# A change to a kernel

A Trainium2 kernel in Tile. Each change is traced through the code before it is run; then its result is given, and at the end why.

## The inputs

The reference program's inputs, by name, type and shape:

~~~text
x: float32 [8, 512, 256]
cond_1024: float32 [8, 256]
L0_cond_router_w: float32 [8, 256]
L0_cond_router_t_w: float32 [8, 256]
L0_cond_router_bias: float32 [8]
L0_cond_sw1: float32 [512, 256]
L0_cond_sw3: float32 [512, 256]
L0_cond_sw2: float32 [256, 512]
L0_cond_rw1: float32 [8, 128, 256]
L0_cond_rw2: float32 [8, 256, 128]
L1_cond_W1: float32 [256, 256]
L1_cond_b1: float32 [256]
L1_cond_W2: float32 [256, 256]
L1_cond_b2: float32 [256]
L2_cond_base_up: float32 [256, 256]
L2_cond_base_down: float32 [256, 256]
L2_cond_ln_gamma: float32 [256]
L2_cond_ln_beta: float32 [256]
L2_cond_W1: float32 [256, 256]
L2_cond_bias1: float32 [256]
L2_cond_W2: float32 [256, 8192]
L2_cond_bias2: float32 [8192]
L3_cond_Wxz: float32 [256, 256]
L3_cond_bxz: float32 [256]
L3_cond_Whz: float32 [256, 256]
L3_cond_bhz: float32 [256]
L3_cond_Wxr: float32 [256, 256]
L3_cond_bxr: float32 [256]
L3_cond_Whr: float32 [256, 256]
L3_cond_bhr: float32 [256]
L3_cond_Wxh: float32 [256, 256]
L3_cond_bxh: float32 [256]
L3_cond_Whh: float32 [256, 256]
L3_cond_bhh: float32 [256]
L3_cond_Whq: float32 [256, 256]
L3_cond_bhq: float32 [256]
~~~

## The kernel

This version passes the check below.

~~~python
from contextlib import ExitStack
import concourse.bass as bass
import concourse.tile as tile
from concourse import mybir
from concourse.bass import ts
from concourse.masks import make_identity
from concourse._compat import with_exitstack
F32 = mybir.dt.float32
AF = mybir.ActivationFunctionType
ALU = mybir.AluOpType
AX = mybir.AxisListType
PSUM = bass.MemoryType.PSUM
DRAM = bass.MemoryType.DRAM
P = 128
B, T, C = 8, 512, 256
KC = C // P
E = 8
HS = 512
HC = HS // P
R = 8
BR = B * R
WS = 32
NW = T // WS
NT = B * WS
H2 = NT // P
UNITS = 72
BEFORE = 32
TC = 16
NTC = T // TC
NQ = 4
FQ = C // NQ
GS = 4
NG = TC // GS
TO = 64
HELD = 12
EPS_GATE = 1e-09
EPS_LN = 1e-05
THIRD = 1.0 / 3.0
RSQRT2 = 0.7071067811865476
V_B1, V_B2, V_GAMMA, V_BETA, V_BIAS1 = 0, 1, 2, 3, 4
V_HQ = 5
A_L1W1, A_L1W2, A_DOWN, A_UP, A_L2W1 = 0, 1, 2, 3, 4
W_A1, W_B1, W_A2, W_B2 = 0, 1, 2, 3
STEP = 2.56
LAST = 462
MARGIN = 0.2
TAKES = {"PE": 0.65, "ACT": 0.45, "DVE": 0.4, "POOL": 0.8, "SP": 4.0}
class Ring:
    def __init__(self, pool, tag, shape, bufs):
        self.pool, self.tag, self.shape = pool, tag, shape
        self.held = [None] * bufs
        self.made = 0
    def free_at(self):
        last = self.held[self.made % len(self.held)]
        if last is None:
            return -1.0e9
        if any(u.done is None for u in last.users):
            return None
        return max(u.done for u in last.users)
    def take(self, lazy):
        self.held[self.made % len(self.held)] = lazy
        self.made += 1
        return self.pool.tile(
            self.shape, F32, name=f"{self.tag}_{self.made}", tag=self.tag
        )
class Lazy:
    def __init__(self, ring):
        self.ring, self.tile, self.users = ring, None, []
    def get(self):
        if self.tile is None:
            self.tile = self.ring.take(self)
        return self.tile
class Job:
    def __init__(self, eng, fn, deps, lazies, takes=None):
        self.eng, self.fn, self.lazies = eng, fn, lazies
        self.deps = [d for d in deps if d is not None]
        self.takes = TAKES[eng] if takes is None else takes
        self.done = None
        for z in lazies:
            z.users.append(self)
    def ready(self, now):
        for d in self.deps:
            if d.done is None:
                return False
            if d.eng != self.eng and d.done + MARGIN > now:
                return False
        for z in self.lazies:
            if z.tile is None:
                at = z.ring.free_at()
                if at is None or at + MARGIN > now:
                    return False
        return True
    def emit(self, now):
        self.done = now + self.takes
        return self.fn()
class Jobs:
    def __init__(self):
        self.queues = {e: [] for e in TAKES}
        self.urgent = {e: [] for e in TAKES}
        self.last = {e: [] for e in TAKES}
    def add(self, eng, fn, deps=(), lazies=(), takes=None, queue=None):
        job = Job(eng, fn, list(deps), list(lazies), takes)
        (self.queues if queue is None else queue)[eng].append(job)
        return job
    def ready(self, eng, now):
        qs = (self.urgent[eng], self.queues[eng])
        return sum(j.ready(now) for q in qs for j in q[:40])
    def fill(self, eng, now, most, ahead=40, then=None):
        n = 0
        while n < most:
            for q in (self.urgent[eng], self.queues[eng], self.last[eng]):
                job = next((j for j in q[:ahead] if j.ready(now)), None)
                if job is not None:
                    break
            else:
                return n
            q.remove(job)
            made = job.emit(now)
            if then is not None:
                then(made)
            now += job.takes
            n += 1
        return n
    def left(self, eng):
        return len(self.queues[eng]) + len(self.urgent[eng])
    def drain(self, now=0.0, leave=0):
        while any(q for d in (self.queues, self.urgent, self.last) for q in d.values()):
            for eng, most in (("SP", 9), ("PE", 2), ("ACT", 2), ("DVE", 3), ("POOL", 3)):
                self.fill(eng, now, most)
            now += 1.0
            if leave and self.left("PE") <= leave:
                break
@with_exitstack
def cond_resid_kernel(
    ctx: ExitStack,
    tc: tile.TileContext,
    xT: bass.AP,
    condT: bass.AP,
    sw13: bass.AP,
    sw2: bass.AP,
    rw1: bass.AP,
    rw2: bass.AP,
    router: bass.AP,
    router_bias: bass.AP,
    sq_a: bass.AP,
    sq_b: bass.AP,
    vecs: bass.AP,
    bias_rows: bass.AP,
    w2: bass.AP,
    bias2: bass.AP,
    outT: bass.AP,
):
    nc = tc.nc
    tt = nc.vector.tensor_tensor
    stt = nc.vector.scalar_tensor_tensor
    def after(later, *earlier):
        for e in earlier:
            tc.add_manual_dep(
                later.ins,
                e.ins.name,
                mybir.DependencyInfo(
                    mybir.DependencyClass.Sync, mybir.DependencyReason.DATA
                ),
                reason="order of transfers and of shared ports",
            )
    def implied(later, *earlier):
        for e in earlier:
            tc.declare_no_dep(later.ins, e.ins, reason="through another engine")
    const = ctx.enter_context(tc.tile_pool(name="const", bufs=1))
    dram = ctx.enter_context(tc.tile_pool(name="dram", bufs=1, space=DRAM))
    cond = const.tile([P, KC, B], F32, name="cond")
    nc.sync.dma_start(out=cond, in_=condT)
    rout = const.tile([P, 2, KC, E], F32, name="rout")
    nc.sync.dma_start(out=rout, in_=router)
    vec = const.tile([P, 6, KC], F32, name="vec")
    nc.sync.dma_start(out=vec, in_=vecs)
    rbias = const.tile([P, E], F32, name="rbias")
    nc.sync.dma_start(out=rbias, in_=router_bias.broadcast_to([P, E]))
    wsq_a = const.tile([P, KC, 5, C], F32, name="wsq_a")
    nc.gpsimd.dma_start(
        out=wsq_a.rearrange("p k n o -> p k (n o)"),
        in_=sq_a.rearrange("(k p) o -> p k o", p=P),
    )
    xw, xg = [], []
    xs, outs_ = [
        a.rearrange("(k p) (b t) -> p k b t", p=P, t=T) for a in (xT, outT)
    ]
    def load_x(n):
        t0 = len(xw) * WS
        t = const.tile([P, KC, B, n * WS], F32, name=f"x{len(xg)}")
        xg.append((t0, t))
        made = [
            nc.sync.dma_start(out=t[:, k], in_=xs[:, k, :, t0 : t0 + n * WS])
            for k in range(KC)
        ]
        xw.extend(t[:, :, :, ts(i, WS)] for i in range(n))
        return made
    sw13_sb = const.tile([P, 2, KC, HS], F32, name="sw13_sb")
    sw2_sb = const.tile([P, HC, C], F32, name="sw2_sb")
    rw1_sb = const.tile([P, KC, E, P], F32, name="rw1_sb")
    rw2_sb = const.tile([P, E, C], F32, name="rw2_sb")
    first_x = load_x(2)
    for g in range(2):
        nc.sync.dma_start(
            out=sw13_sb[:, g], in_=sw13[g].rearrange("(k p) h -> p k h", p=P)
        )
    nc.sync.dma_start(out=sw2_sb, in_=sw2.rearrange("(k p) d -> p k d", p=P))
    load_rw1 = nc.gpsimd.dma_start(
        out=rw1_sb.rearrange("p k e h -> p k (e h)"),
        in_=rw1.rearrange("(k p) h -> p k h", p=P),
    )
    after(load_rw1, *first_x)
    nc.gpsimd.dma_start(out=rw2_sb.rearrange("p e d -> p (e d)"), in_=rw2)
    ident = const.tile([P, P], F32, name="ident")
    make_identity(nc, ident)
    ones = const.tile([P, P], F32, name="ones")
    nc.vector.memset(ones, 1.0)
    inv_c = const.tile([P, P], F32, name="inv_c")
    nc.vector.memset(inv_c, 1.0 / C)
    prio = const.tile([P, E], F32, name="prio")
    for e in range(E):
        nc.vector.memset(prio[:, e : e + 1], float(E - e))
    own = const.tile([P, B], F32, name="own")
    nc.vector.tensor_reduce(
        own[:BR].rearrange("p (b o) -> p b o", o=1),
        ident[:BR, :BR].rearrange("p (b r) -> p b r", r=R),
        AX.X,
        ALU.add,
    )
    lr2 = const.tile([P, KC, B], F32, name="lr2")
    comb_d = dram.tile([NW, H2, E, P], F32, name="comb_d")
    w_d = dram.tile([4, B, R, C], F32, name="w_d")
    low_in = const.tile([P, 2, KC, BR], F32, name="low_in")
    low_out = const.tile([P, 2, C], F32, name="low_out")
    nc.vector.memset(low_out, 0.0)
    us = []
    for n in range(2):
        u = const.tile([P, NT], F32, name=f"u{n}")
        nc.vector.memset(u, 0.0)
        us.append(u)
    fw = ctx.enter_context(tc.tile_pool(name="fw", bufs=1))
    ps_f = ctx.enter_context(tc.tile_pool(name="ps_f", bufs=1, space=PSUM))
    def pool_of(name, bufs, space=None):
        kw = {} if space is None else {"space": space}
        return ctx.enter_context(tc.tile_pool(name=name, bufs=bufs, **kw))
    def ring(name, shape, bufs, space=None):
        return Ring(pool_of("r_" + name, bufs, space), name, shape, bufs)
    pair = [P, 2, NT]
    r_h = ring("hp", pair, 2, PSUM)
    r_acc = ring("acc", pair, 1, PSUM)
    r_m = ring("misc", pair, 1, PSUM)
    r_sig = ring("sig", [P, NT], 3)
    r_lin = ring("lin", [P, NT], 2)
    r_g = ring("g", [P, NT], 6)
    r_gl = ring("gl", [P, NT], 3)
    r_bc = ring("bc", [P, H2, E, P], 2)
    r_x1 = ring("x1", pair, 2)
    r_x2 = ring("x2", pair, 2)
    r_mid = ring("mid", pair, 2)
    r_xt = ring("xt", [P, KC, WS, B], 3)
    jobs = Jobs()
    def quads(out, lhs, rhs, start, tiles=NQ):
        for j in range(tiles):
            nc.tensor.matmul(
                out[ts(j, 32)],
                lhs[:, ts(j, 32)],
                rhs,
                start=start,
                stop=False,
                skip_group_check=True,
            )
    def bt(x):
        return x.rearrange("p (b t) -> p b t", t=WS)
    def window_jobs(w, routed, xt):
        add = jobs.add
        x = xw[w]
        def mm(lazy, n, lhs, rhs, start, deps, reads=(), tiles=NQ, takes=None):
            return add(
                "PE",
                lambda: quads(lazy.get()[: 32 * tiles, n], lhs(), rhs(), start, tiles),
                deps,
                [lazy, *reads],
                takes,
            )
        bc = Lazy(r_bc)
        def fetch():
            nc.sync.dma_start(
                out=bc.get().rearrange("p h e t -> p (h e t)"),
                in_=comb_d[w]
                .rearrange("(o h) e t -> o (h e t)", o=1)
                .broadcast_to([P, H2 * E * P]),
            )
        fetched = add("SP", fetch, [routed], [bc])
        acc = Lazy(r_acc)
        order = [None]
        def into_acc(part, lhs, deps):
            for m in range(KC):
                first = order[0] is None
                order[0] = mm(
                    acc,
                    m,
                    lambda m=m: lhs()[:, ts(m, P)],
                    lambda: part.get(),
                    first,
                    [*deps, order[0]],
                    [part],
                )
        def hidden(lazy, n, lhs):
            last = None
            for k in range(KC):
                last = mm(
                    lazy, n, lambda k=k: lhs(k), lambda k=k: x[:, k], k == 0, [last]
                )
            return last
        later = []
        for m in range(HC):
            h, sig, lin, g = Lazy(r_h), Lazy(r_sig), Lazy(r_lin), Lazy(r_g)
            j1 = hidden(h, 0, lambda k, m=m: sw13_sb[:, 0, k, ts(m, P)])
            j3 = hidden(h, 1, lambda k, m=m: sw13_sb[:, 1, k, ts(m, P)])
            a = add(
                "ACT",
                lambda h=h, sig=sig: nc.scalar.activation(
                    sig.get(), h.get()[:, 0], AF.Sigmoid
                ),
                [j1],
                [h, sig],
            )
            d = add(
                "DVE",
                lambda h=h, sig=sig, lin=lin: tt(
                    lin.get(), h.get()[:, 0], sig.get(), ALU.mult
                ),
                [j1, a],
                [h, sig, lin],
            )
            d = add(
                "DVE",
                lambda h=h, lin=lin, g=g: tt(g.get(), h.get()[:, 1], lin.get(), ALU.mult),
                [j3, d],
                [h, lin, g],
            )
            later.append((g, lambda m=m: sw2_sb[:, m], [d]))
            if len(later) > 2:
                into_acc(*later.pop(0))
        for e2 in range(0, E, 2):
            h = Lazy(r_h)
            for n in range(2):
                e = e2 + n
                j = hidden(h, n, lambda k, e=e: rw1_sb[:, k, e, :])
                sig, gl, g = Lazy(r_sig), Lazy(r_gl), Lazy(r_g)
                a = add(
                    "ACT",
                    lambda h=h, sig=sig, n=n: nc.scalar.activation(
                        sig.get(), h.get()[:, n], AF.Erf, scale=RSQRT2
                    ),
                    [j],
                    [h, sig],
                )
                d = add(
                    "DVE",
                    lambda h=h, sig=sig, gl=gl, n=n: stt(
                        gl.get(), sig.get(), 1.0, h.get()[:, n], ALU.add, ALU.mult
                    ),
                    [j, a],
                    [h, sig, gl],
                )
                p = add(
                    "POOL",
                    lambda gl=gl, g=g, e=e: nc.gpsimd.tensor_tensor(
                        g.get().rearrange("p (h t) -> p h t", t=P),
                        gl.get().rearrange("p (h t) -> p h t", t=P),
                        bc.get()[:, :, e, :],
                        ALU.mult,
                    ),
                    [d, fetched],
                    [gl, g, bc],
                )
                later.append((g, lambda e=e: rw2_sb[:, e], [p]))
                if len(later) > 3:
                    into_acc(*later.pop(0))
        for part in later:
            into_acc(*part)
        x1, x2 = Lazy(r_x1), Lazy(r_x2)
        done = []
        for m in range(KC):
            d = add(
                "DVE",
                lambda m=m: stt(
                    bt(x1.get()[:, m]), bt(acc.get()[:, m]), THIRD, x[:, m], ALU.mult, ALU.add
                ),
                [order[0]],
                [acc, x1],
            )
            done.append(
                add(
                    "POOL",
                    lambda m=m: nc.gpsimd.tensor_tensor(
                        x2.get()[:, m].rearrange("p (b t) -> p b t", t=WS),
                        x1.get()[:, m].rearrange("p (b t) -> p b t", t=WS),
                        lr2[:, m, :].rearrange("p (b o) -> p b o", o=1).broadcast_to([P, B, WS]),
                        ALU.mult,
                    ),
                    [d],
                    [x1, x2],
                )
            )
        def adapted(out, n, src, base, deps, first):
            lu = Lazy(r_m)
            last = None
            for k in range(KC):
                last = mm(
                    lu,
                    0,
                    lambda k=k: low_in[:, n, k, :],
                    lambda k=k: src.get()[:, k],
                    k == 0,
                    [*deps, last],
                    [src],
                    tiles=2,
                )
            masked = add(
                "DVE",
                lambda: tt(
                    us[n][:BR].rearrange("p (b t) -> p b t", t=WS),
                    lu.get()[:BR, 0].rearrange("p (b t) -> p b t", t=WS),
                    own[:BR].rearrange("p (b o) -> p b o", o=1).broadcast_to([BR, B, WS]),
                    ALU.mult,
                ),
                [last],
                [lu],
            )
            last = None
            for m in range(KC):
                for k in range(KC):
                    last = mm(
                        out,
                        m,
                        lambda k=k, m=m: wsq_a[:, k, base, ts(m, P)],
                        lambda k=k: src.get()[:, k],
                        m == 0 and k == 0,
                        [*deps, last],
                        [src],
                    )
            ends = []
            for m in range(KC):
                last = mm(
                    out,
                    m,
                    lambda m=m: low_out[:, n, ts(m, P)],
                    lambda: us[n],
                    False,
                    [masked, last],
                )
                ends.append(last)
            return ends
        mid_ps, mid = Lazy(r_h), Lazy(r_mid)
        ends = adapted(mid_ps, 0, x2, A_DOWN, done, True)
        mids = []
        for m in range(KC):
            sig = Lazy(r_sig)
            a = add(
                "ACT",
                lambda m=m, sig=sig: nc.scalar.activation(
                    sig.get(), mid_ps.get()[:, m], AF.Erf, scale=0.5 * RSQRT2
                ),
                [ends[m]],
                [mid_ps, sig],
            )
            mids.append(
                add(
                    "DVE",
                    lambda m=m, sig=sig: stt(
                        mid.get()[:, m], sig.get(), 1.0, mid_ps.get()[:, m], ALU.add, ALU.mult
                    ),
                    [a],
                    [mid_ps, sig, mid],
                )
            )
        up_ps = Lazy(r_h)
        ends = adapted(up_ps, 1, mid, A_UP, mids, True)
        turned = []
        for m in range(KC):
            d = add(
                "DVE",
                lambda m=m: stt(
                    x[:, m], bt(up_ps.get()[:, m]), 0.25, bt(x2.get()[:, m]), ALU.mult, ALU.add
                ),
                [ends[m]],
                [up_ps, x2],
            )
            turned.append(
                add(
                    "POOL",
                    lambda m=m: nc.gpsimd.tensor_copy(
                        xt.get()[:, m], x[:, m].rearrange("p b t -> p t b")
                    ),
                    [d],
                    [xt],
                )
            )
        return turned
    with (
        tc.tile_pool(name="set1", bufs=1) as set1,
        tc.tile_pool(name="w2p", bufs=2) as w2p,
        tc.tile_pool(name="w2q", bufs=4) as w2q,
        tc.tile_pool(name="ps_c", bufs=2, space=PSUM) as ps_c,
        tc.tile_pool(name="ps_r", bufs=1, space=PSUM) as ps_r,
    ):
        prod = set1.tile([P, KC, B, E], F32, name="prod")
        for k in range(KC):
            for b in range(B):
                nc.vector.tensor_scalar(
                    prod[:, k, b, :], rout[:, 1, k, :], cond[:, k, b : b + 1], None, ALU.mult
                )
        tb_ps = ps_c.tile([P, B, E], F32, name="tb_ps", tag="misc")
        for k in range(KC):
            nc.tensor.matmul(
                tb_ps.rearrange("p b e -> p (b e)"),
                ones,
                prod[:, k].rearrange("p b e -> p (b e)"),
                start=(k == 0),
                stop=(k == KC - 1),
            )
        tbias = set1.tile([P, H2, E], F32, name="tbias")
        for j in range(NQ):
            nc.vector.tensor_copy(
                tbias[ts(j, 32)],
                tb_ps[ts(j, 32)].rearrange("p (h j) e -> p j h e", j=NQ)[:, j],
            )
        log_ps = ps_r.tile([P, NW, H2, E], F32, name="log_ps", tag="logits")
        def route(ws):
            first, n = ws[0], len(ws)
            for w in ws:
                for h in range(H2):
                    for k in range(KC):
                        for j in range(NQ):
                            nc.tensor.matmul(
                                log_ps[ts(j, 32), w, h, :],
                                xw[w][:, k, NQ * h + j, :],
                                rout[:, 0, k, :],
                                start=(k == 0),
                                stop=False,
                                skip_group_check=True,
                            )
            J = n * H2
            def rt(name, last=E):
                return set1.tile([P, J, last], F32, name=f"{name}_{first}")
            def bc(t):
                return t.broadcast_to([P, J, E])
            logit = rt("logit")
            tt(
                logit.rearrange("p (w h) e -> p w h e", h=H2),
                log_ps[:, first : first + n],
                tbias.rearrange("p (o h) e -> p o h e", o=1).broadcast_to([P, n, H2, E]),
                ALU.add,
            )
            s = rt("s")
            nc.scalar.activation(s, logit, AF.Sigmoid)
            rb3 = rbias.rearrange("p (o e) -> p o e", o=1)
            pr3 = prio.rearrange("p (o e) -> p o e", o=1)
            sel = rt("sel")
            tt(sel, s, bc(rb3), ALU.add)
            hot = []
            for i in range(2):
                top = rt(f"top{i}", 1)
                nc.vector.tensor_reduce(top, sel, AX.X, ALU.max)
                rank = rt(f"rank{i}")
                tt(rank, sel, bc(top), ALU.is_equal)
                tt(rank, rank, bc(pr3), ALU.mult)
                best = rt(f"best{i}", 1)
                nc.vector.tensor_reduce(best, rank, AX.X, ALU.max)
                one = rt(f"one{i}")
                tt(one, rank, bc(best), ALU.is_equal)
                hot.append(one)
                if i == 0:
                    stt(sel, one, -3.0e38, sel, ALU.mult, ALU.add)
            both = rt("both")
            tt(both, hot[0], hot[1], ALU.add)
            ssel = rt("ssel")
            tt(ssel, s, both, ALU.mult)
            den = rt("den", 1)
            nc.vector.tensor_reduce(den, ssel, AX.X, ALU.add)
            some = rt("some", 1)
            nc.vector.tensor_scalar(some, den, EPS_GATE, None, ALU.is_gt)
            rden = rt("rden", 1)
            nc.vector.tensor_scalar(den, den, EPS_GATE, None, ALU.add)
            nc.vector.reciprocal(rden, den)
            stt(rden, rden, 0.5, some, ALU.mult, ALU.mult)
            even = rt("even", 1)
            nc.vector.tensor_scalar(even, some, -0.25, 0.25, ALU.mult, ALU.add)
            comb = rt("comb")
            tt(comb, ssel, bc(rden), ALU.mult)
            tt(both, both, bc(even), ALU.mult)
            tt(comb, comb, both, ALU.add)
            parts = -(-J * E // P)
            rows = J * E // parts
            cT = set1.tile([P, parts, P], F32, name=f"cT_{first}")
            for i in range(parts):
                ct_ps = ps_c.tile([P, P], F32, name=f"ct_ps_{first}_{i}", tag="misc")
                nc.tensor.transpose(
                    ct_ps[:rows],
                    comb.rearrange("p j e -> p (j e)")[:, ts(i, rows)],
                    ident,
                )
                nc.vector.tensor_copy(cT[:rows, i], ct_ps[:rows])
                nc.sync.dma_start(
                    out=comb_d[first : first + n].rearrange("w h e p -> (w h e) p")[
                        ts(i, rows)
                    ],
                    in_=cT[:rows, i],
                )
        route([0, 1])
        def mean_over_features(src, name):
            ps = ps_c.tile([P, B], F32, name=name, tag="misc")
            for k in range(KC):
                nc.tensor.matmul(ps, inv_c, src[:, k, :], start=(k == 0), stop=(k == KC - 1))
            return ps
        mu = mean_over_features(cond, "mu")
        diff = set1.tile([P, KC, B], F32, name="diff")
        for k in range(KC):
            tt(diff[:, k, :], cond[:, k, :], mu, ALU.subtract)
        dsq = set1.tile([P, KC, B], F32, name="dsq")
        tt(dsq, diff, diff, ALU.mult)
        var_ps = mean_over_features(dsq, "var_ps")
        var = set1.tile([P, B], F32, name="var")
        nc.vector.tensor_scalar(var, var_ps, EPS_LN, None, ALU.add)
        sd0 = set1.tile([P, B], F32, name="sd0")
        nc.scalar.activation(sd0, var, AF.Sqrt)
        rs0 = set1.tile([P, B], F32, name="rs0")
        nc.vector.reciprocal(rs0, sd0)
        sd1 = set1.tile([P, B], F32, name="sd1")
        tt(sd1, var, rs0, ALU.mult)
        tt(sd1, sd1, sd0, ALU.add)
        nc.vector.tensor_scalar(sd1, sd1, 0.5, None, ALU.mult)
        rstd = set1.tile([P, B], F32, name="rstd")
        nc.vector.reciprocal(rstd, sd1)
        lnc = set1.tile([P, KC, B], F32, name="lnc")
        for k in range(KC):
            tt(lnc[:, k, :], diff[:, k, :], rstd, ALU.mult)
            nc.vector.tensor_scalar(
                lnc[:, k, :],
                lnc[:, k, :],
                vec[:, V_GAMMA, k : k + 1],
                vec[:, V_BETA, k : k + 1],
                ALU.mult,
                ALU.add,
            )
        def dense_cond(w, src, bias, name):
            ps = ps_c.tile([P, KC, B], F32, name=f"{name}_ps", tag="misc")
            pre = set1.tile([P, KC, B], F32, name=f"{name}_pre")
            for m in range(KC):
                for k in range(KC):
                    nc.tensor.matmul(
                        ps[:, m, :],
                        wsq_a[:, k, w, ts(m, P)],
                        src[:, k, :],
                        start=(k == 0),
                        stop=(k == KC - 1),
                    )
            for m in range(KC):
                nc.vector.tensor_scalar(
                    pre[:, m, :], ps[:, m, :], vec[:, bias, m : m + 1], None, ALU.add
                )
            return pre
        def gated(pre, func, scale, name):
            a = set1.tile([P, KC, B], F32, name=name)
            nc.scalar.activation(a, pre, func, scale=scale)
            return a
        g1_pre = dense_cond(A_L1W1, cond, V_B1, "g1")
        g1 = gated(g1_pre, AF.Sigmoid, 1.0, "g1")
        tt(g1, g1, g1_pre, ALU.mult)
        gate_pre = dense_cond(A_L1W2, g1, V_B2, "gate")
        gate = gated(gate_pre, AF.Sigmoid, 1.0, "gate")
        nc.vector.tensor_scalar(lr2, gate, 2.0, 4.0, ALU.mult, ALU.add)
        hid_pre = dense_cond(A_L2W1, lnc, V_BIAS1, "hid")
        hid_e = gated(hid_pre, AF.Erf, RSQRT2, "hid_e")
        hid2 = set1.tile([P, KC, B], F32, name="hid2")
        stt(hid2, hid_e, 1.0, hid_pre, ALU.add, ALU.mult)
        hid = set1.tile([P, KC, 32], F32, name="hid")
        nc.vector.memset(hid, 0.0)
        nc.vector.tensor_scalar(hid[:, :, :B], hid2, 0.5, None, ALU.mult)
        QC = R * C // NQ
        for q in (W_A2, W_B2, W_B1, W_A1):
            bias = w2p.tile([P, QC], F32, name=f"bias_{q}", tag="bias")
            nc.vector.memset(bias, 0.0)
            for j in range(NQ):
                nc.sync.dma_start(
                    out=bias[32 * j : 32 * j + B],
                    in_=bias2[q : q + 1, ts(j, QC)].broadcast_to([B, QC]),
                )
            gp = ps_c.tile([P, QC], F32, name=f"gp_{q}", tag="misc")
            for k in range(KC):
                w2_sb = w2q.tile([P, R * C], F32, name=f"w2_{q}_{k}", tag="w2")
                nc.gpsimd.dma_start(out=w2_sb, in_=w2[ts(k, P), ts(q, R * C)])
                for j in range(NQ):
                    nc.tensor.matmul(
                        gp[ts(j, 32)],
                        hid[:, k, :],
                        w2_sb[:, ts(j, QC)],
                        start=(k == 0),
                        stop=False,
                        skip_group_check=True,
                    )
            gen = w2p.tile([P, QC], F32, name=f"gen_{q}", tag="gen")
            tt(gen, gp, bias, ALU.add)
            for j in range(NQ):
                nc.sync.dma_start(
                    out=w_d[q, :, ts(j, R // NQ), :],
                    in_=gen[32 * j : 32 * j + B].rearrange("b (r d) -> b r d", d=C),
                )
            w_q = w_d[q].rearrange("b r d -> (b r) d")
            if q in (W_B2, W_A1):
                nc.sync.dma_start(out=low_out[:BR, 0 if q == W_B2 else 1], in_=w_q)
            else:
                low = w2p.tile([P, C], F32, name=f"low_{q}", tag="low")
                nc.sync.dma_start(out=low[:BR], in_=w_q)
                for k in range(KC):
                    lt = ps_c.tile([P, BR], F32, name=f"lt_{q}_{k}", tag="misc")
                    nc.tensor.transpose(lt, low[:BR, ts(k, P)], ident[:BR, :BR])
                    nc.vector.tensor_copy(low_in[:, 0 if q == W_A2 else 1, k, :], lt)
        for n in (2, 4, 8):
            load_x(n)
        route(list(range(2, NW)))
        xts = [Lazy(r_xt) for w in range(NW)]
        ends = [window_jobs(0, None, xts[0])]
        jobs.drain(-2000.0)
        ends.append(window_jobs(1, None, xts[1]))
        jobs.drain(-1000.0, leave=UNITS - BEFORE)
    with (
        tc.tile_pool(name="gw", bufs=1) as gw,
        tc.tile_pool(name="gs", bufs=3) as gs,
        tc.tile_pool(name="ps_g", bufs=2, space=PSUM) as ps_g,
    ):
        wx = gw.tile([P, KC, 3, C], F32, name="wx")
        for g, n in enumerate((0, 2, 1)):
            nc.gpsimd.dma_start(
                out=wx[:, :, g, :],
                in_=sq_b[:, ts(n, C)].rearrange("(k p) o -> p k o", p=P),
            )
        wh = gw.tile([P, KC, 4, C], F32, name="wh")
        h0 = gw.tile([P, KC, B], F32, name="h0")
        for j in range(NQ):
            nc.scalar.dma_start(
                out=wh[ts(j, 32)].rearrange("q i n o -> q i (n o)"),
                in_=sq_b[ts(j, FQ), 3 * C : 7 * C].rearrange("(i q) o -> q i o", q=32),
            )
            for i in range(KC):
                nc.scalar.dma_start(
                    out=h0[ts(j, 32), i, :],
                    in_=condT[64 * (j % 2) + 32 * i : 64 * (j % 2) + 32 * i + 32, j // 2, :],
                )
        brow = gw.tile([P, NQ, 3, FQ], F32, name="brow")
        nc.vector.memset(brow, 0.0)
        for n in range(2):
            for at, g in enumerate((0, 2, 1)):
                nc.sync.dma_start(
                    out=brow[n : n + 1, :, at],
                    in_=bias_rows[:, ts(3 * n + g, C)].rearrange("o (j f) -> o j f", f=FQ),
                )
        G_R, G_ZH, G_HH, G_Q = 0, 1, 2, 3
        RH, G_Z = slice(0, 2), 2
        s_h, s_rh, d0s = [], [], []
        for u in range(GS):
            s = gw.tile([P, KC, GS, B, 2], F32, name=f"s_h{u}")
            nc.vector.memset(s, 0.0)
            s_h.append(s)
            s = gw.tile([P, KC, GS, B], F32, name=f"s_rh{u}")
            nc.vector.memset(s, 0.0)
            s_rh.append(s)
            s = gw.tile([P, KC, B, 2], F32, name=f"d0_{u}")
            nc.vector.memset(s, 0.0)
            d0s.append(s)
        def new_gates(c):
            rh = ps_g.tile([P, NG, 2, FQ], F32, name=f"grh_{c}", tag="grh")
            z = ps_g.tile([P, NG, FQ], F32, name=f"gz_{c}", tag="gz")
            return rh, z
        def across(out, lhs, rhs, start=False):
            return [
                nc.tensor.matmul(
                    out[ts(j, 32)],
                    lhs,
                    rhs[:, ..., ts(j, FQ)],
                    start=start,
                    stop=False,
                    skip_group_check=True,
                )
                for j in range(NQ)
            ]
        def biases(gates):
            rh, z = gates
            def bias(out, row, first):
                for j in range(NQ):
                    groups = out.shape[1]
                    nc.tensor.matmul(
                        out[ts(j, 32)],
                        ones[:, 0:32],
                        row[:, j : j + 1].broadcast_to([P, groups, *row.shape[2:]]),
                        start=first,
                        stop=False,
                        skip_group_check=True,
                    )
            half = NG // 2
            return [
                lambda: bias(rh[:, :half], brow[:, :, RH], True),
                lambda: bias(rh[:, half:], brow[:, :, RH], False),
                lambda: bias(z, brow[:, :, G_Z], True),
            ]
        def project(g, gates):
            rh, z = gates
            n, w = g % NG, g * GS // WS
            assert all(j.done is not None for j in ends[w]), g
            x = xts[w].get()
            t0 = g * GS % WS
            parts = []
            for k in range(KC):
                xk = x[:, k, t0 : t0 + GS, :]
                parts.append(lambda k=k, xk=xk: across(rh[:, n], xk, wx[:, k, RH]))
                parts.append(lambda k=k, xk=xk: across(z[:, n], xk, wx[:, k, G_Z]))
            return parts
        def recur(out, g, s):
            made = []
            for k in range(KC):
                made += across(out, s(k), wh[:, k, g])
            return made
        def state(u):
            return lambda k: s_h[u][:, k, :, :, 1]
        last_out = {}
        def output_jobs(c, hist, copied):
            queue = jobs.urgent if c < HELD else jobs.last
            ps = Lazy(r_m)
            last = None
            for m in range(KC):
                for k in range(KC):
                    last = jobs.add(
                        "PE",
                        lambda m=m, k=k: quads(
                            ps.get()[:, m, : TC * B],
                            wh[:, k, G_Q, ts(m, P)],
                            hist[:, k].rearrange("p t b -> p b t"),
                            k == 0,
                        ),
                        [last, copied],
                        [ps],
                        0.45,
                        queue,
                    )
            t0 = c * TC
            at, tile_x = [g for g in xg if g[0] <= t0][-1]
            def finish(m):
                x = tile_x[:, m, :, t0 - at : t0 - at + TC]
                stt(
                    x,
                    ps.get()[:, m, : TC * B].rearrange("p (b t) -> p b t", t=TC),
                    vec[:, V_HQ, m : m + 1],
                    x,
                    ALU.add,
                    ALU.add,
                )
                t1 = t0 + TC
                n = TO if t1 <= T - TO else 2 * TC if t1 == T - 2 * TC else TC
                if t1 % n == 0 and (n < TO or t1 % TO == 0) and t1 != T - 3 * TC:
                    nc.sync.dma_start(
                        out=outs_[:, m, :, t1 - n : t1],
                        in_=tile_x[:, m, :, t1 - n - at : t1 - at],
                    )
            for m in range(KC):
                last_out[c] = jobs.add(
                    "DVE", lambda m=m: finish(m), [last], [ps], 0.3, queue
                )
        with tc.manual_schedule():
            gates = new_gates(0)
            for part in biases(gates):
                part()
            for g in range(2):
                for part in project(g, gates):
                    part()
            nc.vector.tensor_copy(s_h[0][:, :, 0, :, 1], h0)
            for w in range(2, NW):
                ends.append(window_jobs(w, None, xts[w]))
            projected = [Job("PE", None, [], [xts[w]]) for w in range(NW)]
            hists = [
                gw.tile([P, KC, TC, B], F32, name=f"hist_{c}") for c in range(NTC)
            ]
            readers = {}
            all_left = jobs.left("PE")
            def behind(s):
                return jobs.left("PE") > all_left * (1.0 - (s + 1) / LAST)
            def late(s):
                return not jobs.left("PE")
            copying = None
            acted = []
            used = {}
            acts = {
                g: [gw.tile([P, FQ], F32, name=f"{g}_{i}") for i in range(2)] for g in "rzc"
            }
            upcoming, parts, bias_parts = gates, [], []
            for c in range(NTC):
                hist = hists[c]
                gates = upcoming
                for t in range(TC):
                    s = c * TC + t
                    n, u = t // GS, t % GS
                    v = (u + 1) % GS
                    rh, z = gates
                    now = s * STEP
                    def act(pre, func, name):
                        a = acts[name][s % 2]
                        ins = nc.scalar.activation(a, pre, func)
                        implied(ins, *used.get((name, s % 2), ()))
                        used[(name, s % 2)] = [ins]
                        return a, ins
                    def transposed(dst, src, name):
                        ins = nc.vector.transpose(
                            dst.rearrange("p i u b -> p i (u b)"),
                            src.rearrange("p (i r) -> p i r", i=KC),
                        )
                        used[(name, s % 2)].append(ins)
                    h = s_h[u][:, :, u, :, 1]
                    made = recur(rh[:, n, 0], G_R, state(u))
                    for mm in made:
                        implied(mm, *acted)
                    r, act_r = act(rh[:, n, 0], AF.Sigmoid, "r")
                    if copying is not None:
                        copying(now + 1.0)
                    rT = gs.tile([P, KC, GS, B], F32, name=f"rT_{s}", tag="rT")
                    transposed(rT, r, "r")
                    prod = tt(s_rh[u][:, :, u, :], rT[:, :, u, :], h, ALU.mult)
                    implied(prod, *readers.get(("rh", u), ()))
                    made_z = recur(z[:, n], G_ZH, state(u))
                    for mm in made_z:
                        implied(mm, *acted)
                    readers[("h", u)] = made + made_z
                    zg, act_z = act(z[:, n], AF.Sigmoid, "z")
                    zT = gs.tile([P, KC, GS, B], F32, name=f"zT_{s}", tag="zT")
                    transposed(zT, zg, "z")
                    d1 = gs.tile([P, KC, GS, B, 2], F32, name=f"d1_{s}", tag="d1")
                    d0 = d0s[u]
                    tt(d1[:, :, u, :, 1], zT[:, :, u, :], h, ALU.mult)
                    nc.vector.tensor_scalar(
                        d0[:, :, :, 1], zT[:, :, u, :], -1.0, 1.0, ALU.mult, ALU.add
                    )
                    jobs.fill("SP", now, 1)
                    ahead = s + 5
                    part = None
                    if c + 1 < NTC and t == 6:
                        upcoming = new_gates(c + 1)
                        bias_parts = biases(upcoming)
                    if 2 * GS <= ahead < T:
                        if ahead % GS == 0:
                            assert not parts
                            of = upcoming if ahead // TC > c else gates
                            parts = project(ahead // GS, of)
                        part = parts.pop(0)
                        if ahead % WS == WS - 1:
                            projected[ahead // WS].done = now + 1.0
                    jobs.fill("PE", now + 0.45, 1 if behind(s) or late(s) else 0)
                    if part is not None and ahead % 2 == 0:
                        part()
                        part = None
                    jobs.fill("ACT", now + 1.2, 1)
                    made = recur(rh[:, n, 1], G_HH, lambda k, q=s_rh[u]: q[:, k])
                    for mm in made:
                        implied(mm, *acted, act_r)
                    readers[("rh", u)] = made
                    cand, act_c = act(rh[:, n, 1], AF.Tanh, "c")
                    if part is not None:
                        part()
                    if bias_parts and t >= 7:
                        bias_parts.pop(0)()
                    jobs.fill("PE", now + 1.51, 2 if behind(s) else 1 if late(s) else 0)
                    jobs.fill("ACT", now + 2.05, 1)
                    transposed(d1[:, :, :, :, 0], cand, "c")
                    acted = acted[-3 * GS :] + [act_r, act_z, act_c]
                    for k in range(KC):
                        new = nc.vector.tensor_tensor_scan(
                            s_h[v][:, k, v].rearrange("p b w -> p (b w)"),
                            d0[:, k].rearrange("p b w -> p (b w)"),
                            d1[:, k, u].rearrange("p b w -> p (b w)"),
                            0.0,
                            ALU.mult,
                            ALU.add,
                        )
                        implied(new, *readers.get(("h", v), ()))
                    at = now + 2.65
                    jobs.fill("POOL", at, 1, then=lambda made: after(made, new))
                    jobs.fill("DVE", at, 2 if jobs.ready("DVE", at) > 1 else 1)
                    def copying(at, hist=hist, t=t, v=v):
                        nc.scalar.copy(
                            hist[:, :, t, :], s_h[v][:, :, v, :, 1]
                        )
                        last_copy.done = at + 0.2
                    last_copy = Job("ACT", None, [], [])
                output_jobs(c, hist, last_copy)
            copying(0.0)
            jobs.drain(T * STEP)
def _laid_out(i):
    import numpy as np
    def t2(name):
        return np.asarray(i[name]).T
    def vec(name):
        return np.asarray(i[name]).reshape(KC, P)
    def cols(a):
        return a.reshape(KC, P, -1).transpose(1, 0, 2)
    l0, l1, l2, l3 = "L0_cond_", "L1_cond_", "L2_cond_", "L3_cond_"
    router = np.stack([cols(t2(l0 + "router_w")), cols(t2(l0 + "router_t_w"))], 1)
    sq_a = [t2(l1 + "W1"), t2(l1 + "W2"), np.asarray(i[l2 + "base_down"])]
    sq_a += [t2(l2 + "base_up"), np.asarray(i[l2 + "W1"])]
    gates = "rzh"
    sq_b = [t2(f"{l3}Wx{g}") for g in gates] + [t2(f"{l3}Wh{g}") for g in gates]
    sq_b.append(t2(l3 + "Whq"))
    vecs = [l1 + "b1", l1 + "b2", l2 + "ln_gamma", l2 + "ln_beta", l2 + "bias1"]
    vecs.append(l3 + "bhq")
    rows = [f"{l3}bx{g}" for g in gates] + [f"{l3}bh{g}" for g in gates]
    return {
        "xT": np.asarray(i["x"]).reshape(B * T, C).T,
        "condT": cols(t2("cond_1024")),
        "sw13": np.stack([t2(l0 + "sw1"), t2(l0 + "sw3")]),
        "sw2": t2(l0 + "sw2"),
        "rw1": np.asarray(i[l0 + "rw1"]).transpose(2, 0, 1).reshape(C, E * P),
        "rw2": np.asarray(i[l0 + "rw2"]).transpose(2, 0, 1).reshape(P, E * C),
        "router": router,
        "router_bias": np.asarray(i[l0 + "router_bias"]).reshape(1, E),
        "sq_a": np.stack(sq_a, 1).reshape(C, -1),
        "sq_b": np.stack(sq_b, 1).reshape(C, -1),
        "vecs": np.stack([vec(n) for n in vecs]).transpose(2, 0, 1),
        "bias_rows": np.concatenate([np.asarray(i[n]) for n in rows]).reshape(1, -1),
        "w2": np.asarray(i[l2 + "W2"]).reshape(C, 4, C, R).transpose(0, 1, 3, 2).reshape(C, -1),
        "bias2": np.asarray(i[l2 + "bias2"]).reshape(4, C, R).transpose(0, 2, 1).reshape(4, -1),
    }
def kernel(**inputs):
    import numpy as np
    import concourse.bacc as bacc
    from concourse.bass_utils import run_bass_kernel_spmd
    nc = bacc.Bacc("TRN2", target_bir_lowering=False, num_devices=1)
    arrays, args = {}, []
    for name, a in _laid_out(inputs).items():
        a = np.ascontiguousarray(a)
        arrays[f"in_{name}_dram"] = a
        args.append(
            nc.dram_tensor(
                f"in_{name}_dram", a.shape, mybir.dt.from_np(a.dtype), kind="ExternalInput"
            ).ap()
        )
    args.append(nc.dram_tensor("out_0_dram", (C, B * T), F32, kind="ExternalOutput").ap())
    with tile.TileContext(nc) as tc:
        cond_resid_kernel(tc, *args)
    r = run_bass_kernel_spmd(nc, [arrays], core_ids=[0])
    got = r.results[0]["out_0_dram"]
    return np.ascontiguousarray(got.T).reshape(B, T, C)
~~~

## The check

Each version is built for the chip and then run in the instruction-level simulator with its race detector on. The run must end, and the outputs must be finite and agree with the reference within bounds. A version can fail by a data race, a semaphore race, a deadlock, NaN or inf, wrong values, a read of memory that it has not written, or a refusal by the build. The simulator fills memory that was never written with NaN and refuses most reads of bytes that still belong to an earlier tile. Tile gives a tile its slot at its first write; tiles of one tag take their slots in the order in which the code first writes them, while other ready work may be reordered; a deadlock over slots is found when the kernel is built.

## Change 1, to the kernel above

~~~diff
--- before.py
+++ after.py
@@ -283,14 +283,14 @@
                 takes,
             )
         bc = Lazy(r_bc)
-        def fetch():
+        def fetch(e2):
             nc.sync.dma_start(
-                out=bc.get().rearrange("p h e t -> p (h e t)"),
-                in_=comb_d[w]
-                .rearrange("(o h) e t -> o (h e t)", o=1)
-                .broadcast_to([P, H2 * E * P]),
-            )
-        fetched = add("SP", fetch, [routed], [bc])
+                out=bc.get()[:, :, e2 : e2 + 2, :],
+                in_=comb_d[w : w + 1, :, e2 : e2 + 2, :].broadcast_to([P, H2, 2, P]),
+            )
+        fetched = [
+            add("SP", lambda e2=e2: fetch(e2), [routed], [bc]) for e2 in range(0, E, 2)
+        ]
         acc = Lazy(r_acc)
         order = [None]
         def into_acc(part, lhs, deps):
@@ -372,7 +372,7 @@
                         bc.get()[:, :, e, :],
                         ALU.mult,
                     ),
-                    [d, fetched],
+                    [d, fetched[e // 2]],
                     [gl, g, bc],
                 )
                 later.append((g, lambda e=e: rw2_sb[:, e], [p]))
@@ -749,14 +749,17 @@
                     out=h0[ts(j, 32), i, :],
                     in_=condT[64 * (j % 2) + 32 * i : 64 * (j % 2) + 32 * i + 32, j // 2, :],
                 )
-        brow = gw.tile([P, NQ, 3, FQ], F32, name="brow")
-        nc.vector.memset(brow, 0.0)
+        brows = [gw.tile([P, 3, FQ], F32, name=f"brow{n}") for n in range(2)]
         for n in range(2):
-            for at, g in enumerate((0, 2, 1)):
-                nc.sync.dma_start(
-                    out=brow[n : n + 1, :, at],
-                    in_=bias_rows[:, ts(3 * n + g, C)].rearrange("o (j f) -> o j f", f=FQ),
-                )
+            for j in range(NQ):
+                for at, g in enumerate((0, 2, 1)):
+                    at_g = (3 * n + g) * C + j * FQ
+                    nc.sync.dma_start(
+                        out=brows[n][ts(j, 32), at],
+                        in_=bias_rows[:, at_g : at_g + FQ].broadcast_to([32, FQ]),
+                    )
+        brow = brows[0]
+        tt(brow, brow, brows[1], ALU.add)
         G_R, G_ZH, G_HH, G_Q = 0, 1, 2, 3
         RH, G_Z = slice(0, 2), 2
         s_h, s_rh, d0s = [], [], []
@@ -788,23 +791,31 @@
             ]
         def biases(gates):
             rh, z = gates
-            def bias(out, row, first):
-                for j in range(NQ):
-                    groups = out.shape[1]
-                    nc.tensor.matmul(
-                        out[ts(j, 32)],
-                        ones[:, 0:32],
-                        row[:, j : j + 1].broadcast_to([P, groups, *row.shape[2:]]),
-                        start=first,
-                        stop=False,
-                        skip_group_check=True,
-                    )
+            def bias(out, row):
+                groups = out.shape[1]
+                shape = [P, groups, *row.shape[1:]]
+                if row.shape[1] == FQ:
+                    row = row.rearrange("p (o f) -> p o f", o=1)
+                else:
+                    row = row.rearrange("p (o g) f -> p o g f", o=1)
+                return nc.scalar.copy(out, row.broadcast_to(shape))
             half = NG // 2
             return [
-                lambda: bias(rh[:, :half], brow[:, :, RH], True),
-                lambda: bias(rh[:, half:], brow[:, :, RH], False),
-                lambda: bias(z, brow[:, :, G_Z], True),
+                lambda: bias(rh[:, :half], brow[:, RH]),
+                lambda: bias(rh[:, half:], brow[:, RH]),
+                lambda: bias(z, brow[:, G_Z]),
             ]
+        def claim(gates):
+            for out in gates:
+                flat = out.rearrange("p ... -> p (...)")
+                for j in range(NQ):
+                    nc.tensor.matmul(
+                        flat[ts(j, 32)],
+                        ident[:, 0:32],
+                        wx[:, 0, 0:2].rearrange("p g f -> p (g f)")[:, : flat.shape[1]],
+                        start=True,
+                        stop=True,
+                    )
         def project(g, gates):
             rh, z = gates
             n, w = g % NG, g * GS // WS
@@ -868,7 +879,10 @@
                     "DVE", lambda m=m: finish(m), [last], [ps], 0.3, queue
                 )
         with tc.manual_schedule():
-            gates = new_gates(0)
+            both = [new_gates(c) for c in range(2)]
+            for gates in both:
+                claim(gates)
+            gates = both[0]
             for part in biases(gates):
                 part()
             for g in range(2):
@@ -888,6 +902,7 @@
             def late(s):
                 return not jobs.left("PE")
             copying = None
+            biased = []
             acted = []
             used = {}
             acts = {
@@ -918,7 +933,7 @@
                     h = s_h[u][:, :, u, :, 1]
                     made = recur(rh[:, n, 0], G_R, state(u))
                     for mm in made:
-                        implied(mm, *acted)
+                        implied(mm, *acted, *biased)
                     r, act_r = act(rh[:, n, 0], AF.Sigmoid, "r")
                     if copying is not None:
                         copying(now + 1.0)
@@ -928,7 +943,7 @@
                     implied(prod, *readers.get(("rh", u), ()))
                     made_z = recur(z[:, n], G_ZH, state(u))
                     for mm in made_z:
-                        implied(mm, *acted)
+                        implied(mm, *acted, *biased)
                     readers[("h", u)] = made + made_z
                     zg, act_z = act(z[:, n], AF.Sigmoid, "z")
                     zT = gs.tile([P, KC, GS, B], F32, name=f"zT_{s}", tag="zT")
@@ -943,7 +958,7 @@
                     ahead = s + 5
                     part = None
                     if c + 1 < NTC and t == 6:
-                        upcoming = new_gates(c + 1)
+                        upcoming = new_gates(c + 1) if c else both[1]
                         bias_parts = biases(upcoming)
                     if 2 * GS <= ahead < T:
                         if ahead % GS == 0:
@@ -960,15 +975,16 @@
                     jobs.fill("ACT", now + 1.2, 1)
                     made = recur(rh[:, n, 1], G_HH, lambda k, q=s_rh[u]: q[:, k])
                     for mm in made:
-                        implied(mm, *acted, act_r)
+                        implied(mm, *acted, *biased, act_r)
                     readers[("rh", u)] = made
                     cand, act_c = act(rh[:, n, 1], AF.Tanh, "c")
                     if part is not None:
                         part()
+                    jobs.fill("PE", now + 1.51, 2 if behind(s) else 1 if late(s) else 0)
                     if bias_parts and t >= 7:
-                        bias_parts.pop(0)()
-                    jobs.fill("PE", now + 1.51, 2 if behind(s) else 1 if late(s) else 0)
-                    jobs.fill("ACT", now + 2.05, 1)
+                        biased.append(bias_parts.pop(0)())
+                    else:
+                        jobs.fill("ACT", now + 2.05, 1)
                     transposed(d1[:, :, :, :, 0], cand, "c")
                     acted = acted[-3 * GS :] + [act_r, act_z, act_c]
                     for k in range(KC):
~~~

### Trace

1. Hunks in order.
- `fetch(e2)`: the one broadcast DMA into `bc` becomes four, each on a two-expert slice. `fetched` becomes a list, and Pool jobs use `fetched[e // 2]`.
- `brow`: the zero-filled [P,4,3,64] tile becomes two [P,3,64] tiles `brows`, filled by 24 DMAs and added on the Vector engine.
- `biases`: PE matmuls become ScalarE copies into `grh`/`gz`.
- `claim`: new start-flagged matmuls over both slots of `grh` and `gz`.
- Loop: `both` allocates chunks 0 and 1 up front, `upcoming` comes from `both[1]` when c=0, and `biased` is added to the `implied` lists.
- The PE fill moves ahead of the bias part, and the second ACT fill is skipped on bias steps.

2. Fetch shapes. `comb_d[w : w + 1, :, e2 : e2 + 2, :]` is [1,2,2,128], broadcast in dim 0 to [128,2,2,128]. The destination `bc.get()[:, :, e2 : e2 + 2, :]` has the same shape, and its last two dims merge to runs of 256. The four slices 0:2, 2:4, 4:6, 6:8 cover E=8 and are disjoint, so no two DMAs write the same bytes. For e=0,1 the index is 0; for e=7 it is 3, the slice 6:8. `lambda e2=e2` binds early. The consumer `bc.get()[:, :, e, :]` therefore reads only what its own dependency fetched.

3. Can the four-way split pick a slot wrongly? The first fetch of a window calls `get()`, and the other three find `z.tile` set. `bc.users` holds all four fetches and eight Pool jobs, so `free_at` stays None until all are emitted. The SP queue takes its first ready entry, so window w's four precede those of w+1. The slot order follows the code order.

4. Does the slower fetch break `assert all(j.done is not None for j in ends[w])`? `jobs.fill("SP", now, 1)` gives one per step, so four need four steps against about 33 steps per window, and `bc` has two slots. Only fetches two windows ahead wait for old users. In the main loop there are 14 × 4 = 56 fetches in 512 steps. PE units per window: 4·16 halves as hidden 16 + acc 8, routed 16 + 16, adapted 8 + 8 = 72, matching UNITS. PE left at the start is about 14·72 + 40 = 1048. Window 15's units end near s=462, and its project begins at ahead=480, s=475. Window 2 ends near s=49 against s=59. About ten steps remain for the DVE and Pool tail. ACT loses three of 32 fills per chunk, with 14 window jobs per 32 steps, so it does not become the bottleneck.

5. `brows`. `at_g = (3 * n + g) * C + j * FQ`; the largest is 5·256 + 192 = 1472, plus 64 = 1536, exactly the row length. For each n, four 32-partition quadrants × three slots are written, so all 128 partitions hold data before `tt(brow, brow, brows[1], ALU.add)`. Quadrant j gets feature block j, summed over n, in gate order (0,2,1), as the old matmul with `ones` summed rows 0 and 1. Both inputs start at partition 0. The two tiles take 1536 bytes per partition against 3072 before.

6. Copy shapes. For `rh[:, :half]`, out is [P,2,2,64] and row [P,2,64]; `row.shape[1]` is 2, so it becomes [P,1,2,64] broadcast to [P,2,2,64]. For z, row is [P,64], shape [P,4,64], and the first branch gives [P,1,64]. `shape` is computed before `row` is rebound. ScalarE writes fp32 to PSUM, a legal 4-byte write; the source is SBUF.

7. Will the next matmul add to the copied bias or overwrite it? The Trainium skill (PSUM) states that ScalarE writes neither set nor clear the written bits, and that a matmul without the first flag adds only where the bit is set. The bits must come from `claim`. `rh` flattens to 4·2·64 = 512 columns, a whole 2 KiB bank; `wx[:, 0, 0:2]` flattens to 512. z uses 256 columns. j=0..3 covers the four quadrants, each start clearing only its own quadrant's bank and then setting every column used. `wx` is fully loaded (g=0,1,2), so the claimed data is finite.

8. Do the bits last? `ps_g` has two slots per tag, and `both` claims both slots of each. Banks: `hp` 2, `acc` 1, `misc` 1, `grh` 2, `gz` 2 = 8, so no other tag shares a gate bank. `across` has `start=False` everywhere, and the old starting bias matmuls are gone. Chunk 2 onward lands in a claimed slot whichever frees, and bits persist there. The copies replace old data in full: `rh[:, :2]`, `rh[:, 2:]`, then all of z.

9. Order of claim and copy: both touch the same tile, no `implied` names the pair, so Tile orders ScalarE after PE. For chunk c+1 ≥ 2, the first copy is the first write of a reused slot and waits for the old tile's release, which covers chunk c−1's accessors; those were issued before t=7 of chunk c. No circular wait arises, and no later PE work is needed.

10. The riskiest edit: `implied(mm, *acted, *biased)` drops recur's direct dependency on the copy. Is another path left? Copies are issued at t=7, 8, 9 of chunk c. Projection parts for chunk c+1 start when s+5 reaches the next chunk, t=11: rh k=0 at t=11, z k=0 at t=12, rh k=1 at t=13, z k=1 at t=14. `project` calls `across` with no `implied`, so these matmuls keep their waits on the ScalarE copies. Recur for group 0 comes at the next chunk's t=0, later on PE. The skill (tensor engine) states that matmuls start and complete in program order, so recur follows a matmul that already waited.

11. The second half: group n=2 of chunk c+1 is projected from its t=3 to t=6, and recurs at t=8. Its projection overlaps the copy of `rh[:, 2:]` and waits on it too, if the bank-level wait of t=11 had not covered it already. Chunk 0's copies never enter `biased`, so its recurs keep direct dependencies. At the last chunk `c + 1 < NTC` fails and no copy is made.

12. Bank conflict: a copy goes into the upcoming chunk's banks while recur works on the other slot's banks. No PE instruction touches the upcoming banks between t=7 and t=11.

13. `biased.append(bias_parts.pop(0)())` needs a return value; `bias` returns `nc.scalar.copy(...)`, whose `.ins` is used as for `activation`. `out.rearrange("p ... -> p (...)")` relies on ellipsis support in the pattern; the printed lines do not show that support, so it stays a small residue.

14. Weighing: no fault found. The riskiest new access is recur adding onto a ScalarE-seeded bank with its dependency removed. It is closed by `project`'s undeclared `across` matmuls ahead of it on PE and by `claim` setting the bits in both slots. The forecast is a pass, with residual doubt over the ellipsis pattern and the schedule shift.

Verdict before the run: it passes the check (chance of passing: 85 in 100).

### Result

The version was refused by the build.

~~~text
AssertionError: matmul output free dimension mismatch: expected 4 (rhs free dimension), but got 512
  line 1062, in kernel: cond_resid_kernel(tc, *args)
  line 884, in cond_resid_kernel: claim(gates)
  line 812, in claim: nc.tensor.matmul(
~~~

## Trying a fix

The message sets an rhs free size of 4 against an output of 512, at `claim`'s matmul. `grh` is [P,4,2,64] per slot, so its free elements are 4 · 2 · 64 = 512. The rhs is cut by `[:, : flat.shape[1]]`, and `wx[:, 0, 0:2]` has 512 columns before the cut. A cut to 4 means that `flat.shape[1]` is NG = 4: the added `out.rearrange("p ... -> p (...)")` left the free dims unmerged, likely because the pattern gives the group no named axes. Step 13 only held this pattern as a doubt. `gz`, [P,4,64], would fail likewise, with 256 against 4. A repair can supply a truly flat view for both ranks. Named axes in that one line serve the output and the rhs cut; the ellipsis in `across` is an index that already works.

~~~diff
--- before.py
+++ after.py
@@ -808,5 +808,7 @@
         def claim(gates):
             for out in gates:
-                flat = out.rearrange("p ... -> p (...)")
+                flat = out.rearrange(
+                    "p n g f -> p (n g f)" if len(out.shape) == 4 else "p n f -> p (n f)"
+                )
                 for j in range(NQ):
                     nc.tensor.matmul(
~~~

The views become [P,512] for `grh` and [P,256] for `gz`, so the rhs is cut to 512 and 256 and each quadrant's matmul stays in one bank. No tile or instruction is added. What the refusal hid now runs for the first time: accumulation onto ScalarE copies, the `biased` exemptions and the later fetches. `project` still waits on the copies, and the claimed bits persist in both slots, so a pass is likely. Chance of passing: 77 in 100.

The patched version passed the check.

The run confirms that the named axes let both claims build, and that the copied biases, the `biased` exemptions and the split fetch pass together; no run tested any of these alone, and the patched version was not run on a chip. The patch cures the fault for the check, adds no order and gives up no part of the change. Why the ellipsis left the axes unmerged stays a guess, marked "likely". The printed code shows no second place to mend.

## Why change 1 failed

The deciding rule is the build's own: outside FP8 DoubleRow, a matmul's output and its moving operand must have the same free size. Before the change the bias matmuls passed `out[ts(j, 32)]` unflattened, with `row` broadcast to `[P, groups, *row.shape[2:]]`, with `groups` read from the output itself, so no width was read from a rearranged view.

On a chip. The build refuses this version, so no program exists and nothing reaches a chip.

The trace in hindsight. Step 7 went wrong. It wrote "`rh` flattens to 4·2·64 = 512 columns", taking for granted that `"p ... -> p (...)"` merges all the axes behind `p`. It never evaluated `flat.shape[1]` as the number that cuts the moving operand.

Step 13 quoted the very pattern, noted that the printed lines show no support for it, and still left it as "a small residue". The other flattening rearranges in the kernel name their axes, such as `"p b e -> p (b e)"`, so this form had no working example in the code. Carrying the doubt through to the slice would have given two sizes to compare at the first `claim(gates)`.

Step 4's phrase "4·16 halves" matches no count; the rest of its sum, 16 + 8 + 32 + 16 = 72, holds.

To carry over. When an added matmul takes its operand's width from the `shape` of a rearranged view, evaluate that shape under both readings of an unproven pattern such as `(...)`, and compare the operand's free size with the output's.
